# A change to a kernel

A Trainium2 kernel in Tile for eight cores. Each change is traced through the code before it is run; then its result is given, and at the end why.

## The inputs

From the reference program:

~~~python
kernel_name = 'mk_seq_preln_d1_jaxref_r8_926a77'
~~~

The reference program's inputs, by name, type and shape, before any split over the cores:

~~~text
L0_attn_hidden_states: bfloat16 [8, 512, 256]
L0_attn_wq: bfloat16 [256, 256]
L0_attn_wk: bfloat16 [256, 256]
L0_attn_wv: bfloat16 [256, 256]
L0_attn_wo: bfloat16 [256, 256]
L0_attn_rel_pos: bfloat16 [127, 8]
L0_ffn_w_gate_up: bfloat16 [2048, 256]
L0_ffn_w_proj: bfloat16 [256, 1024]
~~~

## The kernel

This version passes the check below.

~~~python
import math
import numpy as np
import ml_dtypes
import concourse.bass as bass
import concourse.tile as tile
from concourse import mybir
F32 = mybir.dt.float32
BF16 = mybir.dt.bfloat16
ALU = mybir.AluOpType
ACT = mybir.ActivationFunctionType
AX = mybir.AxisListType
ENG = mybir.EngineType
S = 512
D = 256
NH = 32
HD = 8
NJ = 8
SQ8 = math.sqrt(8.0)
KAPPA = 2.4
BAND = 252
ND = 4
BLOCKS = [(0, 256), (256, 128), (384, 128)]
GROUP = [list(range(8))]
def input_shard_spec():
    ax = ("core_a", "core_b", "hbm")
    return {
        "L0_attn_hidden_states": (ax, None, None),
        "L0_ffn_w_gate_up": (ax, None),
        "L0_ffn_w_proj": (None, ax),
    }
def _constants():
    q = np.arange(512)
    kc = np.zeros((128, 512), np.float32)
    sm = np.zeros((16, 640), np.float32)
    f = np.zeros((128, 388), np.float32)
    for g in range(4):
        kc[32 * g + 8:32 * g + 16] = -2.0
        kc[32 * g + 16:32 * g + 24] = 1.0
        for r in range(2):
            for c in range(4):
                kc[32 * g + 24 + 4 * r + c] = (q // 128) == c
    for kind in range(2):
        for r in range(2):
            for c in range(4):
                p = 8 * kind + 4 * r + c
                for g in range(4):
                    sm[p, 32 * g + 24 + 4 * r + c] = 1.0
                sm[p, 128:640] = (q < c * 128 - 62) if kind == 0 else (q > c * 128 + 189)
                f[p, 0] = float(r == 1)
                f[p, 1] = 1.0 if r == 0 else -1.0
    eye = np.concatenate([np.eye(128), np.eye(128)[::-1], kc], axis=1)
    f[:, 2] = np.where((np.arange(128) % 32) // 8 == 1, 0.0, -3e38)
    j = np.arange(380)
    f[np.clip(252 - j, 0, 126), 8 + j] = 1.0
    bf = ml_dtypes.bfloat16
    return sm.astype(bf), eye.astype(bf), f
def kernel(tc, ins, outs):
    nc = tc.nc
    V, A, T, G = nc.vector, nc.scalar, nc.tensor, nc.gpsimd
    x_in = ins["L0_attn_hidden_states"]
    out = outs[0]
    sm_np, eye_np, cf_np = _constants()
    sm_d = nc.inline_tensor(sm_np, name="csm")
    eye_d = nc.inline_tensor(eye_np, name="ceye")
    cf_d = nc.inline_tensor(cf_np, name="cf32")
    scrc_d = nc.inline_tensor(np.broadcast_to(eye_np[None, :, 256:768], (4, 128, 512)).copy(), name="cscr")
    scr_k = nc.dram_tensor("scr_k", [4, 128, S], BF16)
    scr_q = nc.dram_tensor("scr_q", [4, 128, S], BF16)
    brow_d = nc.dram_tensor("brow_scratch", [1, 384], BF16)
    with (
        tc.sbuf_pool(name="persist", bufs=1) as pp,
        tc.sbuf_pool(name="work", bufs=2) as wk,
        tc.sbuf_pool(name="epool", bufs=16) as ep,
        tc.psum_pool(name="ps_s", bufs=2) as ps,
        tc.psum_pool(name="ps_v", bufs=1) as pv,
        tc.psum_pool(name="ps_m", bufs=3) as pm,
        tc.manual_schedule(engines={ENG.PE, ENG.DVE, ENG.Activation, ENG.Pool, ENG.SP}),
    ):
        x = pp.tile([128, 4, D], BF16, name="x")
        wraw = {}
        def load_x(h):
            nc.sync.dma_start(out=x[:, 2 * h:2 * h + 2, :],
                              in_=x_in[0, 256 * h:256 * h + 256, :].rearrange("(t p) d -> p t d", p=128))
        def load_w(n, e):
            wraw[n] = pp.tile([128, 2, D], BF16, name="raw_" + n)
            e.dma_start(out=wraw[n][:], in_=ins["L0_attn_" + n][:, :].rearrange("(c p) d -> p c d", p=128))
        eye = pp.tile([128, 768], BF16, name="eye")
        cf = pp.tile([128, 388], F32, name="cf_sb")
        sm = pp.tile([16, 640], BF16, name="sm")
        rp = pp.tile([127, HD], BF16, name="rp")
        rp16 = pp.tile([16, HD], BF16, name="rp16")
        rpa = ins["L0_attn_rel_pos"][:, :]
        load_w("wk", nc.scalar)
        load_x(0)
        nc.scalar.dma_start(out=eye[:, 0:128], in_=eye_d[:, 0:128])
        load_w("wq", nc.sync)
        load_x(1)
        nc.sync.dma_start(out=rp16[0:8, :], in_=bass.AP(rpa.tensor, 126 * HD, [[0, 8], [1, HD]]))
        nc.sync.dma_start(out=rp16[8:16, :], in_=bass.AP(rpa.tensor, 0, [[0, 8], [1, HD]]))
        nc.sync.dma_start(out=cf[:, 0:8], in_=cf_d[:, 0:8])
        nc.sync.dma_start(out=sm[:], in_=sm_d[:, :])
        nc.sync.dma_start(out=eye[:, 128:768], in_=eye_d[:, 128:768])
        nc.sync.dma_start(out=rp[:], in_=ins["L0_attn_rel_pos"][:, :])
        nc.sync.dma_start(out=cf[:, 8:388], in_=cf_d[:, 8:388])
        load_w("wv", nc.sync)
        load_w("wo", nc.sync)
        wg = pp.tile([128, 2, D], BF16, name="wg")
        nc.sync.dma_start(out=wg[:], in_=ins["L0_ffn_w_gate_up"][:, :].rearrange("(c p) d -> p c d", p=128))
        wpj = pp.tile([128, 2, 128], BF16, name="wpj")
        nc.sync.dma_start(out=wpj[:], in_=ins["L0_ffn_w_proj"][:, :].rearrange("(c p) d -> p c d", p=128))
        ident = eye[:, 0:128]
        flip = eye[:, 128:256]
        kconst = eye[:, 256:768]
        lim = cf[:, 2:3]
        wz = pp.tile([128, 512], BF16, name="wz")
        V.memset(wz[:], 0.0)
        def warm(n):
            for _ in range(n):
                p = pv.tile([128, 512], F32, name="v")
                T.matmul(p[:], wz[:, 0:128], wz[:], start=True, stop=True)
        wqT = pp.tile([128, 2, ND, 4, 32], BF16, name="wqT")
        wkT = pp.tile([128, 2, ND, 4, 32], BF16, name="wkT")
        V.memset(wkT[:].bitcast(F32), 0.0)
        V.memset(wqT[:].bitcast(F32), 0.0)
        neghalf = pp.tile([128, 4], F32, name="neghalf")
        G.memset(neghalf[:], -0.5)
        half = pp.tile([128, 2], F32, name="half")
        G.memset(half[:], 0.5)
        erow = pp.tile([1, 384], BF16, name="erow")
        G.memset(erow[:], 0.0)
        vaug = pp.tile([128, 4, NH, 32], BF16, name="vaug")
        G.memset(vaug[:].rearrange("p t h d -> p (t h d)").bitcast(F32), 0.0)
        ones = pp.tile([128, 1], BF16, name="ones")
        def ln_stats(src, n, pre):
            st = wk.tile([128, n, 6], F32, name=pre + "st")
            mv = wk.tile([128, n, 2], F32, name=pre + "mv")
            ve = wk.tile([128, n], F32, name=pre + "ve")
            for t in range(n):
                V.bn_stats(out=st[:, t, :], in_=src[:, t, :])
            for t in range(n):
                V.bn_aggr(out=mv[:, t, :], in_=st[:, t, :])
            V.tensor_scalar(out=ve[:], in0=mv[:, :, 1], scalar1=1e-5, scalar2=None, op0=ALU.add)
            return mv, ve
        def ln_pow(ve, n, pre):
            rs = wk.tile([128, n], F32, name=pre + "rs")
            G.tensor_tensor(out=rs[:], in0=ve[:], in1=neghalf[:, 0:n], op=ALU.pow)
            return rs
        def ln_norm(src, n, dst, mv, rs):
            for t in range(n):
                V.tensor_scalar(out=dst[:, t, :], in0=src[:, t, :], scalar1=mv[:, t, 0:1],
                                scalar2=rs[:, t:t + 1], op0=ALU.subtract, op1=ALU.mult)
        def wtr(src):
            p = pm.tile([128, 2, D], BF16, name="m")
            for c in range(2):
                for o in range(2):
                    T.transpose(p[:, c, o * 128:(o + 1) * 128], src[:, o, c * 128:(c + 1) * 128], ident)
            return p
        def pad_copy(p, dst, o):
            A.copy(out=dst[:, :, :, :, o:o + 8].rearrange("p c j g d -> p c (j g) d"),
                   in_=p[:, :, 0:32 * ND].rearrange("p c (n d) -> p c n d", d=8))
        warm(8)
        xn = pp.tile([128, 4, D], BF16, name="xn")
        xnT = pp.tile([128, 2, S], BF16, name="xnT")
        sqs = wk.tile([128, 2, D], F32, name="sqs")
        kn = pp.tile([128, 2], F32, name="kn")
        for c in range(2):
            A.activation(out=sqs[:, c, :], in_=wraw["wk"][:, c, :], func=ACT.Square, accum_out=kn[:, c:c + 1])
        mv0, ve0 = ln_stats(x[:, 0:2, :], 2, "a")
        rs0 = ln_pow(ve0, 2, "a")
        G.tensor_tensor(out=kn[:], in0=kn[:], in1=half[:], op=ALU.pow)
        mv1, ve1 = ln_stats(x[:, 2:4, :], 2, "a")
        rs1 = ln_pow(ve1, 2, "a")
        G.memset(vaug[:, :, :, 8:9], 1.0)
        G.memset(ones[:], 1.0)
        fr = pp.tile([16, 1], F32, name="fr")
        V.tensor_reduce(out=fr[:], in_=rp16[:], axis=AX.X, op=ALU.add)
        V.tensor_scalar(out=fr[:], in0=fr[:], scalar1=SQ8 / HD, scalar2=None, op0=ALU.mult)
        ln_norm(x[:, 0:2, :], 2, xn[:, 0:2, :], mv0, rs0)
        fh = pp.tile([16, 1], BF16, name="fh")
        V.tensor_copy(out=fh[:], in_=fr[:])
        wqs = pp.tile([128, 2, D], BF16, name="raw_wqs")
        for c in range(2):
            V.tensor_scalar(out=wqs[:, c, :], in0=wraw["wq"][:, c, :], scalar1=kn[:, c:c + 1], scalar2=KAPPA,
                            op0=ALU.mult, op1=ALU.mult)
        fb = pp.tile([16, 1], F32, name="fb")
        V.tensor_tensor(out=fb[:], in0=fh[:], in1=cf[0:16, 1:2], op=ALU.mult)
        fs = pp.tile([16, 1], F32, name="fs")
        V.scalar_tensor_tensor(out=fs[:], in0=fr[:], scalar=cf[0:16, 0:1], in1=fb[:], op0=ALU.mult, op1=ALU.add)
        selT = pp.tile([16, 128], BF16, name="selT")
        V.tensor_scalar(out=selT[:], in0=sm[:, 0:128], scalar1=fs[:], scalar2=None, op0=ALU.mult)
        dense = pp.tile([128, 3, 2, 128], BF16, name="dense")
        pwk = wtr(wraw["wk"])
        pad_copy(pwk, wkT, 0)
        pwq = wtr(wraw["wq"])
        pad_copy(pwq, wqT, 0)
        def xtrans(h):
            xp = ps.tile([128, 2, 256], BF16, name="s")
            for t in range(2):
                for c in range(2):
                    T.transpose(xp[:, c, t * 128:(t + 1) * 128], xn[:, 2 * h + t, c * 128:(c + 1) * 128], ident)
            V.tensor_copy(out=xnT[:, :, 256 * h:256 * h + 256], in_=xp[:])
        warm(2)
        xtrans(0)
        ln_norm(x[:, 2:4, :], 2, xn[:, 2:4, :], mv1, rs1)
        pwqs = wtr(wqs)
        pad_copy(pwqs, wqT, 8)
        pad_copy(pwqs, wqT, 16)
        qconst = pp.tile([128, S], BF16, name="qconst")
        pqc = ps.tile([128, S], F32, name="s")
        T.matmul(pqc[:], selT[:], sm[:, 128:640], start=True, stop=True)
        A.copy(out=qconst[:], in_=pqc[:])
        A.copy(out=dense[:, 0], in_=pwk[:, :, 128:256])
        A.copy(out=dense[:, 1], in_=pwq[:, :, 128:256])
        A.copy(out=dense[:, 2], in_=pwqs[:, :, 128:256])
        warm(1)
        qa = [pp.tile([128, S], BF16, name=f"qa{j}") for j in range(NJ)]
        ka = [pp.tile([128, S], BF16, name=f"ka{j}") for j in range(NJ)]
        qd = pp.tile([128, 4, S], BF16, name="qd")
        nc.sync.dma_start(out=scr_k[:, :, :], in_=scrc_d[:, :, :])
        def proj_mm(j, isq, lo, n):
            w = (wqT if isq else wkT)
            p = pm.tile([128, n], F32, name="m")
            for c in range(2):
                T.matmul(p[:], w[:, c, j, :, :].rearrange("p g d -> p (g d)"), xnT[:, c, lo:lo + n],
                         start=(c == 0), stop=(c == 1))
            return p
        def proj_ev(p, j, isq, lo, n):
            if isq:
                V.scalar_tensor_tensor(out=qa[j][:, lo:lo + n], in0=p[:], scalar=lim, in1=qconst[:, lo:lo + n],
                                       op0=ALU.max, op1=ALU.add)
            else:
                V.tensor_tensor(out=ka[j][:, lo:lo + n], in0=p[:], in1=kconst[:, lo:lo + n], op=ALU.add)
        band = pp.tile([128, BAND], BF16, name="band")
        bandr = pp.tile([128, BAND], BF16, name="bandr")
        wvT = pp.tile([128, 2, D], BF16, name="wvT")
        woT = pp.tile([128, 2, D], BF16, name="woT")
        ctxn = pp.tile([128, 4, D], BF16, name="ctxn")
        rcs = pp.tile([128, 4, NJ, 4, 1], F32, name="rcs")
        h1 = pp.tile([128, 4, D], F32, name="h1")
        wall = pp.tile([128, 8, 768], BF16, name="wall")
        class Grp:
            pass
        units = []
        for b, (q0, Q) in enumerate(BLOCKS):
            for j in range(NJ):
                g = Grp()
                g.b, g.q0, g.Q, g.j, g.es = b, q0, Q, j, {}
                nch = 512 // Q
                for cp in range(4 // nch):
                    for gp in range(2):
                        units.append((g, gp, [cp * nch + k for k in range(nch)]))
                g.last = len(units) - 1
        NU = len(units)
        stiles = {}
        def qk(u, dummy=0):
            g, gp, cs = units[u]
            sp = ps.tile([128, 2, len(cs), g.Q], F32, name="s")
            if dummy:
                spf = sp[:].rearrange("p a b q -> p (a b q)")
                T.matmul(spf[:, 0:dummy], wz[:, 0:128], wz[:, 0:dummy], start=True, stop=True)
            for ci, c in enumerate(cs):
                for gg in range(2):
                    h = gp * 2 + gg
                    T.matmul(sp[:, gg, ci, :], ka[g.j][32 * h:32 * h + 32, c * 128:(c + 1) * 128],
                             qa[g.j][32 * h:32 * h + 32, g.q0:g.q0 + g.Q], start=True, stop=True,
                             tile_position=(32 * h, 0))
            stiles[u] = sp
        def expu(u):
            g, gp, cs = units[u]
            e = ep.tile([128, 2, len(cs), g.Q], BF16, name="e")
            A.activation(out=e[:], in_=stiles.pop(u)[:], func=ACT.Exp, scale=1.0 / SQ8)
            for ci, c in enumerate(cs):
                g.es[gp, c] = (e, ci)
        def bandu(u):
            g, gp, cs = units[u]
            e = g.es[gp, cs[0]][0]
            for ci, c in enumerate(cs):
                lo, hi = max(g.q0, c * 128 - 62), min(g.q0 + g.Q, c * 128 + 190)
                if lo < hi:
                    xo = lo - (c * 128 - 62)
                    ee = e[:, :, ci, lo - g.q0:hi - g.q0]
                    eng = G if hi - lo < 100 else V
                    eng.tensor_tensor(out=ee, in0=ee, in1=band[:, None, xo:xo + hi - lo].broadcast_to([128, 2, hi - lo]),
                                      op=ALU.mult)
        def pvc(g, c):
            if c == 0:
                g.po = pv.tile([128, g.Q], F32, name="v")
            for hh in range(4):
                e, ci = g.es[hh // 2, c]
                T.matmul(g.po[32 * hh:32 * hh + 32, :], vaug[:, c, 4 * g.j + hh, :], e[:, hh % 2, ci, :],
                         start=(c == 0), stop=(c == 3), tile_position=(0, 32 * hh))
            if c == 3:
                g.cu = wk.tile([128, g.Q], BF16, name="cu")
                V.tensor_copy(out=g.cu[:], in_=g.po[:])
        def ctx_t(g):
            ntt = g.Q // 128
            g.pt = pm.tile([128, ntt, 4, 32], BF16, name="m")
            for t in range(ntt):
                T.transpose(g.pt[:, t, :, :].rearrange("p g d -> p (g d)"), g.cu[:, t * 128:(t + 1) * 128], ident)
        def ctx_n(g):
            ntt, t0 = g.Q // 128, g.q0 // 128
            rc = rcs[:, t0:t0 + ntt, g.j, :, :]
            V.reciprocal(out=rc, in_=g.pt[:, :, :, 8:9])
            V.tensor_tensor(out=ctxn[:, t0:t0 + ntt, g.j * 32:(g.j + 1) * 32].rearrange("p t (g d) -> p t g d", g=4),
                            in0=g.pt[:, :, :, 0:8], in1=rc.broadcast_to([128, ntt, 4, 8]), op=ALU.mult)
        def scr_rows(t, off):
            return bass.AP(t, off * S, [[32 * S, 16], [S, 8], [1, S]])
        def dense_mm(i):
            p = pm.tile([128, S], F32, name="m")
            for c in range(2):
                T.matmul(p[:], dense[:, i, c, :], xnT[:, c, :], start=(c == 0), stop=(c == 1))
            return p
        def dense_ev(p, i):
            V.tensor_copy(out=qd[:, i, :], in_=p[:])
            if i == 2:
                V.tensor_scalar(out=qd[:, 3, :], in0=qd[:, 2, :], scalar1=0.0, scalar2=None, op0=ALU.max)
            for src, dst, off in {0: [(0, scr_k, 0)], 1: [(1, scr_q, 0)], 2: [(2, scr_q, 16), (3, scr_q, 8)]}[i]:
                nc.sync.dma_start(out=scr_rows(dst, off), in_=qd[:, src, :])
            if i != 1:
                for j in range(ND, NJ):
                    nc.sync.dma_start(out=(ka if i == 0 else qa)[j][:], in_=(scr_k if i == 0 else scr_q)[j - ND, :, :])
        def qkproj():
            nc.sync.dma_start(out=bass.AP(scr_q, 24 * S, [[S, 8], [32 * S, 16], [1, S]]),
                              in_=qconst[24:32, None, :].broadcast_to([8, 16, S]))
            seq = [(j, isq) for j in range(1, ND) for isq in (False, True)]
            ev = None
            for j, isq in seq:
                if ev:
                    proj_ev(*ev)
                ev = (proj_mm(j, isq, 0, 512), j, isq, 0, 512)
                yield 1024
            proj_ev(*ev)
            ev = None
            for i in (1, 2, 0):
                if ev:
                    dense_ev(*ev)
                ev = (dense_mm(i), i)
                yield 1024
            dense_ev(*ev)
            yield 0
        def vproj():
            ev = None
            for t in range(5):
                if ev:
                    V.tensor_copy(out=vaug[:, t - 1, :, 0:8], in_=ev[:].rearrange("p (h d) -> p h d", d=8))
                if t < 4:
                    ev = pm.tile([128, D], F32, name="m")
                    for c in range(2):
                        T.matmul(ev[:], xnT[:, c, t * 128:(t + 1) * 128], wvT[:, c, :], start=(c == 0), stop=(c == 1))
                    yield 512
            yield 0
        def ffn_weights():
            q_ = {}
            for nm, src, n in (("g", wg, 512), ("p", wpj, 256)):
                ng = n // 64
                w3 = src[:].rearrange("p c (g e) -> p (c g) e", e=64)
                sm_ = wk.tile([128, ng], F32, name="qsm")
                V.tensor_reduce(out=sm_[:], in_=w3, axis=AX.X, op=ALU.add, apply_absolute_value=True)
                yield 0
                sc = wk.tile([128, ng], BF16, name="qsc")
                V.tensor_scalar(out=sc[:], in0=sm_[:], scalar1=1.0 / 64, scalar2=None, op0=ALU.mult)
                V.tensor_scalar(out=sc[:], in0=sc[:], scalar1=1e-8, scalar2=None, op0=ALU.max)
                hp = wk.tile([128, ng], F32, name="qhp")
                V.tensor_scalar(out=hp[:], in0=sc[:], scalar1=0.5, scalar2=None, op0=ALU.mult)
                hn = wk.tile([128, ng], F32, name="qhn")
                V.tensor_scalar(out=hn[:], in0=sc[:], scalar1=-0.5, scalar2=None, op0=ALU.mult)
                yield 0
                ma = wk.tile([128, ng, 64], BF16, name="qma")
                mb = wk.tile([128, ng, 64], BF16, name="qmb")
                bc = lambda t: t[:].rearrange("p (g o) -> p g o", o=1).broadcast_to([128, ng, 64])
                V.tensor_tensor(out=ma[:], in0=w3, in1=bc(hp), op=ALU.is_gt)
                yield 0
                V.tensor_tensor(out=mb[:], in0=w3, in1=bc(hn), op=ALU.is_lt)
                yield 0
                G.tensor_tensor(out=ma[:], in0=ma[:], in1=mb[:], op=ALU.subtract)
                yield 0
                G.tensor_tensor(out=ma[:], in0=ma[:], in1=bc(sc), op=ALU.mult)
                yield 0
                G.tensor_tensor(out=mb[:], in0=ma[:], in1=w3, op=ALU.subtract)
                yield 0
                wq = wk.tile([128, ng, 64], BF16, name="qw" + nm)
                G.tensor_tensor(out=wq[:], in0=w3, in1=mb[:], op=ALU.add)
                yield 0
                q_[nm] = wq[:].rearrange("p g e -> p (g e)")
            yield 0
            yield 0
            pk = pp.tile([128, 768], BF16, name="pk")
            p = pm.tile([128, 768], BF16, name="m")
            for c in range(2):
                for o in range(2):
                    T.transpose(p[:, c * 256 + o * 128:c * 256 + (o + 1) * 128],
                                q_["g"][:, o * 256 + c * 128:o * 256 + (c + 1) * 128], ident)
            for o in range(2):
                T.transpose(p[:, 512 + o * 128:512 + (o + 1) * 128], q_["p"][:, o * 128:(o + 1) * 128], ident)
            yield 768
            V.tensor_copy(out=pk[:], in_=p[:])
            with tc.collective(replica_groups=GROUP, shared_outs=[wall[:]], sems=1) as cc:
                (recv,) = cc.sems
                inc = cc.remote_dma_broadcast_einops(wall[:], pk[:], remote_sem=recv, repeat="R p f -> S p R f")
                cc.wait_inc(recv, inc, acquire=[wall[:]])
            yield 0
            p = wtr(wraw["wo"])
            yield 512
            V.tensor_copy(out=woT[:], in_=p[:])
            yield 0
        def post(b):
            q0, Q = BLOCKS[b]
            ntt, t0 = Q // 128, q0 // 128
            cT = wk.tile([128, 2, Q], BF16, name="cT")
            p = pm.tile([128, 2, Q], BF16, name="m")
            for t in range(ntt):
                for c in range(2):
                    T.transpose(p[:, c, t * 128:(t + 1) * 128], ctxn[:, t0 + t, c * 128:(c + 1) * 128], ident)
            yield 2 * Q
            V.tensor_copy(out=cT[:], in_=p[:])
            yield 0
            ao = pm.tile([128, ntt, D], F32, name="m")
            for t in range(ntt):
                for c in range(2):
                    T.matmul(ao[:, t, :], cT[:, c, t * 128:(t + 1) * 128], woT[:, c, :], start=(c == 0), stop=(c == 1))
            yield 4 * Q
            hh = h1[:, t0:t0 + ntt, :]
            V.tensor_tensor(out=hh, in0=ao[:], in1=x[:, t0:t0 + ntt, :], op=ALU.add)
            mv, ve = ln_stats(hh, ntt, "b")
            rs = ln_pow(ve, ntt, "b")
            yield 0
            yield 0
            hn = wk.tile([128, ntt, D], BF16, name="hn")
            ln_norm(hh, ntt, hn, mv, rs)
            yield 0
            hnT = wk.tile([128, 2, Q], BF16, name="hnT")
            p = pm.tile([128, 2, Q], BF16, name="m")
            for t in range(ntt):
                for c in range(2):
                    T.transpose(p[:, c, t * 128:(t + 1) * 128], hn[:, t, c * 128:(c + 1) * 128], ident)
            yield 2 * Q
            V.tensor_copy(out=hnT[:], in_=p[:])
            yield 0
            hT = wk.tile([128, 8, Q], BF16, name="hT")
            hs = wk.tile([128, 8, Q], BF16, name="hs")
            def act(i, gu):
                th = wk.tile([128, Q], F32, name="th")
                A.activation(out=th[:], in_=gu[:, 0, :], func=ACT.Tanh, scale=0.5)
                a = wk.tile([128, Q], F32, name="aa")
                V.scalar_tensor_tensor(out=a[:], in0=th[:], scalar=1.0, in1=gu[:, 0, :], op0=ALU.add, op1=ALU.mult)
                V.tensor_tensor(out=hT[:, i, :], in0=a[:], in1=gu[:, 1, :], op=ALU.mult)
                G.tensor_tensor(out=hs[:, i, :], in0=hT[:, i, :], in1=hT[:, i, :], op=ALU.mult)
            prev = None
            for i in range(9):
                if prev is not None:
                    act(i - 1, prev)
                if i < 8:
                    prev = pm.tile([128, 2, Q], F32, name="m")
                    for u in range(2):
                        for c in range(2):
                            T.matmul(prev[:, u, :],
                                     wall[:, u * 4 + i // 2, c * 256 + (i % 2) * 128:c * 256 + (i % 2) * 128 + 128],
                                     hnT[:, c, :], start=(c == 0), stop=(c == 1))
                    yield 4 * Q
            yield 0
            yp = pm.tile([128, ntt, D], F32, name="m")
            ss = pm.tile([128, ntt], F32, name="m")
            for t in range(ntt):
                for i in range(8):
                    T.matmul(yp[:, t, :], hT[:, i, t * 128:(t + 1) * 128], wall[:, i, 512:768], start=(i == 0), stop=(i == 7))
                    if i == 3:
                        yield 1024
                yield 1024
            for t in range(ntt):
                for i in range(8):
                    T.matmul(ss[:, t:t + 1], hs[:, i, t * 128:(t + 1) * 128], ones[:], start=(i == 0), stop=(i == 7))
            yield 0
            ms = wk.tile([128, ntt], F32, name="ms")
            V.tensor_scalar(out=ms[:], in0=ss[:], scalar1=1.0 / 1024, scalar2=4 * 1.1920929e-07, op0=ALU.mult, op1=ALU.add)
            rs = wk.tile([128, ntt], F32, name="rs2")
            G.tensor_tensor(out=rs[:], in0=ms[:], in1=neghalf[:, 0:ntt], op=ALU.pow)
            yield 0
            res = pp.tile([128, ntt * D], BF16, name=f"res{b}")
            for t in range(ntt):
                V.scalar_tensor_tensor(out=res[:, t * D:(t + 1) * D], in0=yp[:, t, :], scalar=rs[:, t:t + 1], in1=hh[:, t, :],
                                       op0=ALU.mult, op1=ALU.add)
            ga = pp.tile([128, 8, ntt * D], BF16, name=f"ga{b}")
            with tc.collective(replica_groups=GROUP, shared_outs=[ga[:]], sems=1) as cc:
                (recv,) = cc.sems
                inc = cc.remote_dma_broadcast_einops(ga[:], res[:], remote_sem=recv, repeat="R p f -> S p R f")
                cc.wait_inc(recv, inc, acquire=[ga[:]])
            for t in range(ntt):
                nc.sync.dma_start(
                    out=out[:, q0 + t * 128:q0 + (t + 1) * 128, :].rearrange("r p d -> p r d"),
                    in_=ga[:, :, t * D:(t + 1) * D])
            yield 0
        pk0 = proj_mm(0, False, 0, 256)
        proj_ev(pk0, 0, False, 0, 256)
        pq0 = proj_mm(0, True, 0, 256)
        proj_ev(pq0, 0, True, 0, 256)
        xtrans(1)
        qk(0)
        qk(1)
        pk1 = proj_mm(0, False, 256, 256)
        proj_ev(pk1, 0, False, 256, 256)
        pq1 = proj_mm(0, True, 256, 256)
        proj_ev(pq1, 0, True, 256, 256)
        def band_a():
            r = pp.tile([127, 1], F32, name="r")
            V.tensor_reduce(out=r[:], in_=rp[:], axis=AX.X, op=ALU.add)
            rrow = pm.tile([1, 380], F32, name="m")
            T.matmul(rrow[:], r[:], cf[0:127, 8:388], start=True, stop=True)
            A.activation(out=erow[:, 0:380], in_=rrow[:], func=ACT.Exp, scale=1.0 / HD)
            nc.sync.dma_start(out=brow_d[:, :], in_=erow[:])
            nc.sync.dma_start(out=bandr[:], in_=bass.AP(brow_d, 0, [[1, 128], [1, BAND]]))
        def band_b():
            bandp = pm.tile([128, BAND], F32, name="m")
            T.matmul(bandp[:], flip, bandr[:], start=True, stop=True)
            V.tensor_copy(out=band[:], in_=bandp[:])
        def wv_t():
            p = wtr(wraw["wv"])
            V.tensor_copy(out=wvT[:], in_=p[:])
        band_a()
        wv_t()
        def pull(gens):
            n = 0
            while gens:
                try:
                    n += next(gens[0])
                    return n
                except StopIteration:
                    gens.pop(0)
            return n
        fa, fb_, posts = [qkproj()], [vproj()], []
        sched = {}
        def at(u, fn):
            sched.setdefault(u, []).append(fn)
        pend = []
        WARMCOLS = 320
        BSTART = 4
        def finish_group(u, g):
            pvc(g, 3)
            at(u + 1, lambda: ctx_t(g))
            at(u + 2, lambda: ctx_n(g))
            if g.j == NJ - 1:
                at(u + 3, lambda: posts.append(post(g.b)))
        bq = 0
        u = 0
        while u < NU or pend or any(k >= u for k in sched):
            cols = 0
            if u < NU:
                expu(u)
            if u == BSTART:
                band_b()
            while u >= BSTART and bq < min(u, NU):
                bandu(bq)
                bq += 1
            if pend and pend[0][0] <= u:
                pend.pop(0)[1](u)
            for fn in sched.pop(u, []):
                fn()
            if u < 2 or u % 4 != 3:
                cols += pull(fa)
            if u >= 6 and not fb_ and u < 8:
                fb_.append(ffn_weights())
            cols += pull(fb_)
            if len(posts) > 1:
                pull(posts[1:2])
            cols += pull(posts)
            if u + 2 < NU:
                qk(u + 2, WARMCOLS - cols if cols < WARMCOLS - 128 else 0)
            if u < NU and u == units[u][0].last:
                g = units[u][0]
                if g.Q == 256:
                    s0 = u + 2
                    for c in range(3):
                        pend.append((s0 if g.j else u + 5, lambda u, g=g, c=c: pvc(g, c)))
                    pend.append((s0, lambda u, g=g: finish_group(u, g)))
                else:
                    pend.append((u + 2, lambda u, g=g: (pvc(g, 0), pvc(g, 1))))
                    pend.append((u + 3, lambda u, g=g: (pvc(g, 2), finish_group(u, g))))
            u += 1
        while fa or fb_ or posts:
            pull(fa)
            pull(fb_)
            pull(posts)
~~~

## The check

Each version is built for the chip and then run in the instruction-level simulator with its race detector on. The run must end, and the outputs must be finite and agree with the reference within bounds. A version can fail by a data race, a semaphore race, a deadlock, NaN or inf, wrong values, a read of memory that it has not written, or a refusal by the build. The simulator fills memory that was never written with NaN and refuses most reads of bytes that still belong to an earlier tile. Tile gives a tile its slot at its first write; tiles of one tag take their slots in the order in which the code first writes them, while other ready work may be reordered; a deadlock over slots is found when the kernel is built. The race detector takes semaphore waits and drains, with what follows from them, as order. Queue order serves between TensorE's matmuls and transposes, except in the row-tile case below; on another engine it does not order a compute instruction's write after an earlier compute instruction's read, whatever the distance. It also counts as data races, when nothing orders them, two engines on one PSUM bank and 32-partition quadrant, reads included; two matmuls from different row tiles of one tiling mode into one bank and quadrant; and two Pool instructions in which different Q7 cores both read or both write the same 16 partitions, the cores being counted from each operand's start partition. A wait on an engine's compute instruction covers its earlier compute instructions. Most reads of SBUF or PSUM bytes last written under another tensor's name are refused, padding included.

## Change 1, to the kernel above

~~~diff
--- before.py
+++ after.py
@@ -32,7 +32,7 @@
     q = np.arange(512)
     kc = np.zeros((128, 512), np.float32)
     sm = np.zeros((16, 640), np.float32)
-    f = np.zeros((128, 388), np.float32)
+    f = np.zeros((128, 8), np.float32)
     for g in range(4):
         kc[32 * g + 8:32 * g + 16] = -2.0
         kc[32 * g + 16:32 * g + 24] = 1.0
@@ -48,10 +48,11 @@
                 sm[p, 128:640] = (q < c * 128 - 62) if kind == 0 else (q > c * 128 + 189)
                 f[p, 0] = float(r == 1)
                 f[p, 1] = 1.0 if r == 0 else -1.0
-    eye = np.concatenate([np.eye(128), np.eye(128)[::-1], kc], axis=1)
+    j = np.arange(380)
+    sel = np.zeros((128, 380), np.float32)
+    sel[np.clip(252 - j, 0, 126), j] = 1.0
+    eye = np.concatenate([np.eye(128), np.eye(128)[::-1], kc, sel], axis=1)
     f[:, 2] = np.where((np.arange(128) % 32) // 8 == 1, 0.0, -3e38)
-    j = np.arange(380)
-    f[np.clip(252 - j, 0, 126), 8 + j] = 1.0
     bf = ml_dtypes.bfloat16
     return sm.astype(bf), eye.astype(bf), f
 def kernel(tc, ins, outs):
@@ -70,7 +71,7 @@
     with (
         tc.sbuf_pool(name="persist", bufs=1) as pp,
         tc.sbuf_pool(name="work", bufs=2) as wk,
-        tc.sbuf_pool(name="epool", bufs=16) as ep,
+        tc.sbuf_pool(name="epool", bufs=18) as ep,
         tc.psum_pool(name="ps_s", bufs=2) as ps,
         tc.psum_pool(name="ps_v", bufs=1) as pv,
         tc.psum_pool(name="ps_m", bufs=3) as pm,
@@ -84,24 +85,24 @@
         def load_w(n, e):
             wraw[n] = pp.tile([128, 2, D], BF16, name="raw_" + n)
             e.dma_start(out=wraw[n][:], in_=ins["L0_attn_" + n][:, :].rearrange("(c p) d -> p c d", p=128))
-        eye = pp.tile([128, 768], BF16, name="eye")
-        cf = pp.tile([128, 388], F32, name="cf_sb")
+        eye = pp.tile([128, 1148], BF16, name="eye")
+        cf = pp.tile([128, 8], F32, name="cf_sb")
         sm = pp.tile([16, 640], BF16, name="sm")
         rp = pp.tile([127, HD], BF16, name="rp")
         rp16 = pp.tile([16, HD], BF16, name="rp16")
         rpa = ins["L0_attn_rel_pos"][:, :]
         load_w("wk", nc.scalar)
         load_x(0)
-        nc.scalar.dma_start(out=eye[:, 0:128], in_=eye_d[:, 0:128])
+        nc.sync.dma_start(out=eye[:, 0:128], in_=eye_d[:, 0:128])
         load_w("wq", nc.sync)
         load_x(1)
+        nc.sync.dma_start(out=rp[:], in_=rpa)
+        nc.sync.dma_start(out=eye[:, 768:1148], in_=eye_d[:, 768:1148])
         nc.sync.dma_start(out=rp16[0:8, :], in_=bass.AP(rpa.tensor, 126 * HD, [[0, 8], [1, HD]]))
         nc.sync.dma_start(out=rp16[8:16, :], in_=bass.AP(rpa.tensor, 0, [[0, 8], [1, HD]]))
-        nc.sync.dma_start(out=cf[:, 0:8], in_=cf_d[:, 0:8])
+        nc.sync.dma_start(out=cf[:], in_=cf_d[:, :])
         nc.sync.dma_start(out=sm[:], in_=sm_d[:, :])
         nc.sync.dma_start(out=eye[:, 128:768], in_=eye_d[:, 128:768])
-        nc.sync.dma_start(out=rp[:], in_=ins["L0_attn_rel_pos"][:, :])
-        nc.sync.dma_start(out=cf[:, 8:388], in_=cf_d[:, 8:388])
         load_w("wv", nc.sync)
         load_w("wo", nc.sync)
         wg = pp.tile([128, 2, D], BF16, name="wg")
@@ -115,8 +116,8 @@
         wz = pp.tile([128, 512], BF16, name="wz")
         V.memset(wz[:], 0.0)
         def warm(n):
+            p = pv.tile([128, 512], F32, name="v")
             for _ in range(n):
-                p = pv.tile([128, 512], F32, name="v")
                 T.matmul(p[:], wz[:, 0:128], wz[:], start=True, stop=True)
         wqT = pp.tile([128, 2, ND, 4, 32], BF16, name="wqT")
         wkT = pp.tile([128, 2, ND, 4, 32], BF16, name="wkT")
@@ -129,7 +130,6 @@
         erow = pp.tile([1, 384], BF16, name="erow")
         G.memset(erow[:], 0.0)
         vaug = pp.tile([128, 4, NH, 32], BF16, name="vaug")
-        G.memset(vaug[:].rearrange("p t h d -> p (t h d)").bitcast(F32), 0.0)
         ones = pp.tile([128, 1], BF16, name="ones")
         def ln_stats(src, n, pre):
             st = wk.tile([128, n, 6], F32, name=pre + "st")
@@ -158,7 +158,7 @@
         def pad_copy(p, dst, o):
             A.copy(out=dst[:, :, :, :, o:o + 8].rearrange("p c j g d -> p c (j g) d"),
                    in_=p[:, :, 0:32 * ND].rearrange("p c (n d) -> p c n d", d=8))
-        warm(8)
+        warm(6)
         xn = pp.tile([128, 4, D], BF16, name="xn")
         xnT = pp.tile([128, 2, S], BF16, name="xnT")
         sqs = wk.tile([128, 2, D], F32, name="sqs")
@@ -168,51 +168,66 @@
         mv0, ve0 = ln_stats(x[:, 0:2, :], 2, "a")
         rs0 = ln_pow(ve0, 2, "a")
         G.tensor_tensor(out=kn[:], in0=kn[:], in1=half[:], op=ALU.pow)
-        mv1, ve1 = ln_stats(x[:, 2:4, :], 2, "a")
-        rs1 = ln_pow(ve1, 2, "a")
-        G.memset(vaug[:, :, :, 8:9], 1.0)
-        G.memset(ones[:], 1.0)
-        fr = pp.tile([16, 1], F32, name="fr")
-        V.tensor_reduce(out=fr[:], in_=rp16[:], axis=AX.X, op=ALU.add)
-        V.tensor_scalar(out=fr[:], in0=fr[:], scalar1=SQ8 / HD, scalar2=None, op0=ALU.mult)
+        r = pp.tile([127, 1], F32, name="r")
+        V.tensor_reduce(out=r[:], in_=rp[:], axis=AX.X, op=ALU.add)
+        st1 = wk.tile([128, 2, 6], F32, name="st1")
+        V.bn_stats(out=st1[:, 0, :], in_=x[:, 2, :])
+        rh = pp.tile([127, 2], BF16, name="rh")
+        V.tensor_copy(out=rh[:, 0:1], in_=r[:])
         ln_norm(x[:, 0:2, :], 2, xn[:, 0:2, :], mv0, rs0)
-        fh = pp.tile([16, 1], BF16, name="fh")
-        V.tensor_copy(out=fh[:], in_=fr[:])
+        V.tensor_tensor(out=rh[:, 1:2], in0=r[:], in1=rh[:, 0:1], op=ALU.subtract)
         wqs = pp.tile([128, 2, D], BF16, name="raw_wqs")
         for c in range(2):
             V.tensor_scalar(out=wqs[:, c, :], in0=wraw["wq"][:, c, :], scalar1=kn[:, c:c + 1], scalar2=KAPPA,
                             op0=ALU.mult, op1=ALU.mult)
-        fb = pp.tile([16, 1], F32, name="fb")
-        V.tensor_tensor(out=fb[:], in0=fh[:], in1=cf[0:16, 1:2], op=ALU.mult)
-        fs = pp.tile([16, 1], F32, name="fs")
-        V.scalar_tensor_tensor(out=fs[:], in0=fr[:], scalar=cf[0:16, 0:1], in1=fb[:], op0=ALU.mult, op1=ALU.add)
-        selT = pp.tile([16, 128], BF16, name="selT")
-        V.tensor_scalar(out=selT[:], in0=sm[:, 0:128], scalar1=fs[:], scalar2=None, op0=ALU.mult)
+        fr = pp.tile([16, 1], F32, name="fr")
+        V.tensor_reduce(out=fr[:], in_=rp16[:], axis=AX.X, op=ALU.add)
         dense = pp.tile([128, 3, 2, 128], BF16, name="dense")
         pwk = wtr(wraw["wk"])
         pad_copy(pwk, wkT, 0)
         pwq = wtr(wraw["wq"])
         pad_copy(pwq, wqT, 0)
-        def xtrans(h):
+        A.copy(out=dense[:, 0], in_=pwk[:, :, 128:256])
+        A.copy(out=dense[:, 1], in_=pwq[:, :, 128:256])
+        rrow = ps.tile([1, 380], F32, name="s")
+        for i in range(2):
+            T.matmul(rrow[:], rh[:, i:i + 1], eye[0:127, 768:1148], start=(i == 0), stop=(i == 1))
+        A.activation(out=erow[:, 0:380], in_=rrow[:], func=ACT.Exp, scale=1.0 / HD)
+        nc.sync.dma_start(out=brow_d[:, :], in_=erow[:])
+        bandr = pp.tile([128, BAND], BF16, name="bandr")
+        nc.sync.dma_start(out=bandr[:], in_=bass.AP(brow_d, 0, [[1, 128], [1, BAND]]))
+        def xtr_mm(h):
             xp = ps.tile([128, 2, 256], BF16, name="s")
             for t in range(2):
                 for c in range(2):
                     T.transpose(xp[:, c, t * 128:(t + 1) * 128], xn[:, 2 * h + t, c * 128:(c + 1) * 128], ident)
-            V.tensor_copy(out=xnT[:, :, 256 * h:256 * h + 256], in_=xp[:])
-        warm(2)
-        xtrans(0)
-        ln_norm(x[:, 2:4, :], 2, xn[:, 2:4, :], mv1, rs1)
+            return xp
+        xp0 = xtr_mm(0)
+        V.tensor_scalar(out=fr[:], in0=fr[:], scalar1=SQ8 / HD, scalar2=None, op0=ALU.mult)
+        V.tensor_copy(out=xnT[:, :, 0:256], in_=xp0[:])
+        warm(1)
         pwqs = wtr(wqs)
+        fh = pp.tile([16, 1], BF16, name="fh")
+        V.tensor_copy(out=fh[:], in_=fr[:])
+        V.bn_stats(out=st1[:, 1, :], in_=x[:, 3, :])
+        fb = pp.tile([16, 1], F32, name="fb")
+        V.tensor_tensor(out=fb[:], in0=fh[:], in1=cf[0:16, 1:2], op=ALU.mult)
+        mv1 = wk.tile([128, 2, 2], F32, name="mv1")
+        for t in range(2):
+            V.bn_aggr(out=mv1[:, t, :], in_=st1[:, t, :])
+        fs = pp.tile([16, 1], F32, name="fs")
+        V.scalar_tensor_tensor(out=fs[:], in0=fr[:], scalar=cf[0:16, 0:1], in1=fb[:], op0=ALU.mult, op1=ALU.add)
+        ve1 = wk.tile([128, 2], F32, name="ve1")
+        V.tensor_scalar(out=ve1[:], in0=mv1[:, :, 1], scalar1=1e-5, scalar2=None, op0=ALU.add)
+        rs1 = ln_pow(ve1, 2, "c")
+        selT = pp.tile([16, 128], BF16, name="selT")
+        V.tensor_scalar(out=selT[:], in0=sm[:, 0:128], scalar1=fs[:], scalar2=None, op0=ALU.mult)
         pad_copy(pwqs, wqT, 8)
         pad_copy(pwqs, wqT, 16)
+        G.memset(vaug[:].rearrange("p t h d -> p (t h d)").bitcast(F32), 0.0)
+        G.memset(vaug[:, :, :, 8:9], 1.0)
+        G.memset(ones[:], 1.0)
         qconst = pp.tile([128, S], BF16, name="qconst")
-        pqc = ps.tile([128, S], F32, name="s")
-        T.matmul(pqc[:], selT[:], sm[:, 128:640], start=True, stop=True)
-        A.copy(out=qconst[:], in_=pqc[:])
-        A.copy(out=dense[:, 0], in_=pwk[:, :, 128:256])
-        A.copy(out=dense[:, 1], in_=pwq[:, :, 128:256])
-        A.copy(out=dense[:, 2], in_=pwqs[:, :, 128:256])
-        warm(1)
         qa = [pp.tile([128, S], BF16, name=f"qa{j}") for j in range(NJ)]
         ka = [pp.tile([128, S], BF16, name=f"ka{j}") for j in range(NJ)]
         qd = pp.tile([128, 4, S], BF16, name="qd")
@@ -231,7 +246,6 @@
             else:
                 V.tensor_tensor(out=ka[j][:, lo:lo + n], in0=p[:], in1=kconst[:, lo:lo + n], op=ALU.add)
         band = pp.tile([128, BAND], BF16, name="band")
-        bandr = pp.tile([128, BAND], BF16, name="bandr")
         wvT = pp.tile([128, 2, D], BF16, name="wvT")
         woT = pp.tile([128, 2, D], BF16, name="woT")
         ctxn = pp.tile([128, 4, D], BF16, name="ctxn")
@@ -322,22 +336,17 @@
         def qkproj():
             nc.sync.dma_start(out=bass.AP(scr_q, 24 * S, [[S, 8], [32 * S, 16], [1, S]]),
                               in_=qconst[24:32, None, :].broadcast_to([8, 16, S]))
-            seq = [(j, isq) for j in range(1, ND) for isq in (False, True)]
+            steps = [("d", 1, False), ("d", 1, True), ("x", 0, 0), ("x", 1, 0), ("x", 2, 0)]
+            steps += [("d", j, isq) for j in range(2, ND) for isq in (False, True)]
             ev = None
-            for j, isq in seq:
+            for kind, a_, b_ in steps + [(None, 0, 0)]:
                 if ev:
-                    proj_ev(*ev)
-                ev = (proj_mm(j, isq, 0, 512), j, isq, 0, 512)
+                    ev()
+                if kind == "d":
+                    ev = (lambda p, j, q: lambda: proj_ev(p, j, q, 0, 512))(proj_mm(a_, b_, 0, 512), a_, b_)
+                elif kind == "x":
+                    ev = (lambda p, i: lambda: dense_ev(p, i))(dense_mm(a_), a_)
                 yield 1024
-            proj_ev(*ev)
-            ev = None
-            for i in (1, 2, 0):
-                if ev:
-                    dense_ev(*ev)
-                ev = (dense_mm(i), i)
-                yield 1024
-            dense_ev(*ev)
-            yield 0
         def vproj():
             ev = None
             for t in range(5):
@@ -491,32 +500,31 @@
             yield 0
         pk0 = proj_mm(0, False, 0, 256)
         proj_ev(pk0, 0, False, 0, 256)
+        pqc = ps.tile([128, S], F32, name="s")
+        T.matmul(pqc[:], selT[:], sm[:, 128:640], start=True, stop=True)
+        A.copy(out=qconst[:], in_=pqc[:])
+        A.copy(out=dense[:, 2], in_=pwqs[:, :, 128:256])
+        warm(1)
         pq0 = proj_mm(0, True, 0, 256)
         proj_ev(pq0, 0, True, 0, 256)
-        xtrans(1)
+        ln_norm(x[:, 2:4, :], 2, xn[:, 2:4, :], mv1, rs1)
         qk(0)
         qk(1)
+        xp1 = pm.tile([128, 2, 256], BF16, name="m")
+        for t in range(2):
+            for c in range(2):
+                T.transpose(xp1[:, c, t * 128:(t + 1) * 128], xn[:, 2 + t, c * 128:(c + 1) * 128], ident)
+        V.tensor_copy(out=xnT[:, :, 256:512], in_=xp1[:])
+        pwv = wtr(wraw["wv"])
+        V.tensor_copy(out=wvT[:], in_=pwv[:])
         pk1 = proj_mm(0, False, 256, 256)
         proj_ev(pk1, 0, False, 256, 256)
         pq1 = proj_mm(0, True, 256, 256)
         proj_ev(pq1, 0, True, 256, 256)
-        def band_a():
-            r = pp.tile([127, 1], F32, name="r")
-            V.tensor_reduce(out=r[:], in_=rp[:], axis=AX.X, op=ALU.add)
-            rrow = pm.tile([1, 380], F32, name="m")
-            T.matmul(rrow[:], r[:], cf[0:127, 8:388], start=True, stop=True)
-            A.activation(out=erow[:, 0:380], in_=rrow[:], func=ACT.Exp, scale=1.0 / HD)
-            nc.sync.dma_start(out=brow_d[:, :], in_=erow[:])
-            nc.sync.dma_start(out=bandr[:], in_=bass.AP(brow_d, 0, [[1, 128], [1, BAND]]))
         def band_b():
             bandp = pm.tile([128, BAND], F32, name="m")
             T.matmul(bandp[:], flip, bandr[:], start=True, stop=True)
             V.tensor_copy(out=band[:], in_=bandp[:])
-        def wv_t():
-            p = wtr(wraw["wv"])
-            V.tensor_copy(out=wvT[:], in_=p[:])
-        band_a()
-        wv_t()
         def pull(gens):
             n = 0
             while gens:
@@ -541,6 +549,7 @@
                 at(u + 3, lambda: posts.append(post(g.b)))
         bq = 0
         u = 0
+        acc = 0
         while u < NU or pend or any(k >= u for k in sched):
             cols = 0
             if u < NU:
@@ -550,30 +559,37 @@
             while u >= BSTART and bq < min(u, NU):
                 bandu(bq)
                 bq += 1
+            did_pv = False
             if pend and pend[0][0] <= u:
                 pend.pop(0)[1](u)
+                did_pv = True
             for fn in sched.pop(u, []):
                 fn()
-            if u < 2 or u % 4 != 3:
-                cols += pull(fa)
-            if u >= 6 and not fb_ and u < 8:
+            if u == 6:
                 fb_.append(ffn_weights())
-            cols += pull(fb_)
-            if len(posts) > 1:
-                pull(posts[1:2])
-            cols += pull(posts)
+            cols += pull(fa)
+            if not did_pv or u >= NU:
+                cols += pull(fb_)
+                cols += pull(posts)
+                cols += pull(posts)
+                if len(posts) > 1 or u >= NU:
+                    cols += pull(posts)
+            acc = acc - 600 + cols
+            acc = min(acc, 1200)
             if u + 2 < NU:
-                qk(u + 2, WARMCOLS - cols if cols < WARMCOLS - 128 else 0)
+                d = 0
+                if acc < -200:
+                    d = min(512, -acc // 64 * 64)
+                    acc += d
+                qk(u + 2, d)
             if u < NU and u == units[u][0].last:
                 g = units[u][0]
                 if g.Q == 256:
-                    s0 = u + 2
-                    for c in range(3):
-                        pend.append((s0 if g.j else u + 5, lambda u, g=g, c=c: pvc(g, c)))
-                    pend.append((s0, lambda u, g=g: finish_group(u, g)))
+                    s0 = u + 3
+                    pend.append((s0 if g.j else u + 5, lambda u, g=g: (pvc(g, 0), pvc(g, 1))))
+                    pend.append((s0 + 2, lambda u, g=g: (pvc(g, 2), finish_group(u, g))))
                 else:
-                    pend.append((u + 2, lambda u, g=g: (pvc(g, 0), pvc(g, 1))))
-                    pend.append((u + 3, lambda u, g=g: (pvc(g, 2), finish_group(u, g))))
+                    pend.append((u + 3, lambda u, g=g: (pvc(g, 0), pvc(g, 1), pvc(g, 2), finish_group(u, g))))
             u += 1
         while fa or fb_ or posts:
             pull(fa)
~~~

### Trace

1. The hunks in order.
 - `_constants`: `f` shrinks to 8 columns; the selector becomes bf16 columns 768:1148 of `eye`.
 - Pool `epool` goes from 16 to 18 bufs.
 - The `eye` and `cf` tiles change width, and the loads are reordered.
 - `warm` writes one `v` tile n times; `warm(8)` becomes `warm(6)`.
 - The `vaug` zero memset moves later on Pool.
 - The band row now uses `rh` (two bf16 parts) and `rrow` in tag `s`; `st1`, `mv1`, `ve1` are opened out.
 - `dense` copies, `pqc`, `xp1`, `pwv` and the second `ln_norm` are moved.
 - `qkproj` interleaves the dense steps before heads j=2,3.
 - The main loop changes: `did_pv`, unconditional `pull(fa)`, gated `pull(fb_)`, two or three `pull(posts)`, an `acc` filler, new `pend` times.

2. Constants. `sel[np.clip(252 - j, 0, 126), j] = 1.0` is `[128,380]`; 128+128+512+380 = 1148, which matches the tile and `eye[0:127, 768:1148]`. `kconst` remains 256:768, and `scrc_d` still slices `256:768`. The columns are loaded by three DMAs: 0:128, 128:768 and 768:1148. All bytes have a writer.

3. Is the band row legal? `rh[:, 0:1]` gets bf16 of `r`, and `rh[:, 1:2]` the remainder; both are written before the two matmuls. The pair accumulates into `rrow` with `start=(i == 0)`, one bank, 380 columns. The `bandr` read reaches element 127+251 = 378, inside 384. `erow` is zeroed by Pool and then written 0:380. This closes.

4. PSUM space: `s` has 2 slots of 4096 bytes (4 banks), `v` 1, `m` 3, so 8 banks as before.
 Tag `m` runs pwk, pwq, pwqs, pk0, pq0, xp1, pwv, pk1, pq1. pk0 needs pwk's slot, whose last reader `A.copy(out=dense[:, 0]...` now comes earlier. pwqs's slot is freed by the `dense[:, 2]` copy issued before `pq0`.
 Tag `s` runs rrow, xp0, pqc, qk(0), qk(1); each earlier reader is already issued. No cycle appears.

5. Pool order: `vaug` zero memset, then `vaug[:, :, :, 8:9]`, both from partition 0, so the same cores own the same partitions. Tile tracks the overlap and places the waits. The `vproj` copies come afterwards in the code.

6. Filler: `d = min(512, -acc // 64 * 64)`. At acc = -201 it is 192; the maximum is 512 columns, one bank of `spf`. `qk` then writes with `start=True`, so the filler values vanish. Row tiles gg=0 and gg=1 are 2048 bytes apart, in separate banks.

7. `epool`: group j's four units are used up by u = 4j+8 (group 0 by u=9), so about 10 slots are live at most, under 18. The extra 4 KiB is small, against about 1.5 KiB taken from `cf`.

8. `qkproj` against `qk`. Question: are `ka[j]` and `qa[j]` written before `qk` reads them? `pull` makes one `next` per call, and each trip of the generator first runs the previous `ev()`, then issues a matmul, then yields. `steps` is d1F, d1T, x0, x1, x2, d2F, d2T, d3F, d3T. By u:
 - u=0: matmul k1.
 - u=1: evacuate ka[1]; matmul q1.
 - u=2: evacuate qa[1]; matmul dense 0.
 - u=3: dense_ev 0; matmul dense 1.
 - u=4: dense_ev 1; matmul dense 2.
 - u=5: dense_ev 2; matmul k2.
 - u=6: evacuate ka[2]; matmul q2.
 - u=7: evacuate qa[2]; matmul k3.
 - u=8: evacuate ka[3]; u=9: evacuate qa[3].

 Block 0 has four units per j (nch = 2, two cp, two gp), so j=1 is units 4..7, j=2 is 8..11 and j=3 is 12..15. `qk(u + 2, d)` follows the pull. qk(4) runs at u=2, after qa[1]: good. qk(12) runs at u=10: good. qk(8) runs at u=6 and reads `qa[g.j][32 * h:32 * h + 32, g.q0:g.q0 + g.Q]` with g.j = 2, partitions 0..63, columns 0:256.

9. Does anything else write `qa[2]` by then? The pre-loop projections cover only j=0. The DMAs in `dense_ev` cover `range(ND, NJ)`, that is 4..7. The only writer is `proj_ev(p, 2, True, 0, 512)`, which is issued at u=7. There is a single `pull(fa)` per u and none before the loop. So the four matmuls of unit 8 are written in the code before any write of `qa[2]`. Dependencies follow code order, so the read gets no producer; the later write is only a write after that read. In the old code q2 was evacuated at u=5, because the dense steps came last. This does not close: it is a read of a tile never written.

10. `woT` gets the same question. `ffn_weights` is pulled only when `did_pv` is false. Its yields number 8 per weight, so 16, then two empty ones, the transposes (19), the collective (20), the `wo` transposes (21) and the `woT` copy (22). Pulls fall at u = 6, 7, 11, 13, ... 35, 39, 41: pv work takes u=8, 9, 10, then the even steps, and u=37 for group 8 (due at 36, behind group 7). By u=41 that is 2+13+2 = 17 pulls.

11. `post(0)`: group 7 finishes at u=36 (last 31, s0 = 34, plus 2), so it is appended at u=39. Two pulls there issue the transposes and the `cT` copy. At u=41 the third pull runs `T.matmul(ao[:, t, :], ..., woT[:, c, :], ...)`, when `woT` still lacks its copy. That is a second read before write, later than the first.

12. `vproj`: five pulls at u=0..4 fill `vaug` for t=0..3; `pvc` first runs at u=8. Band: at u=4 units 0..3 are multiplied, and each `pvc` comes at least three steps after its group's last unit. Both close.

13. Weighing. The read of `qa[2]` by qk(8) is fixed by the code order, independent of timing, and is met before the `woT` read. Since Tile gives a slot only at a first write, the build could object, or the NaN fill could surface as NaN; the plainest class is a read of memory never written. The forecast is failure by that read.

Verdict before the run: it reads memory that it has not written, or goes out of bounds (chance of passing: 3 in 100).

### Result

The version read memory that it had not written, or went out of bounds.

~~~text
concourse.bass_interp.WorkerFailure: Worker process crashed during simulation: 1 (exit code 1), 2 (exit code 1), 3 (exit code 1), 4 (exit code 1), 5 (exit code 1), 6 (exit code 1), 7 (exit code 1), 8 (exit code 1)
Worker 1 raised RuntimeError: Attempt to read data for sbuf tensor qa2_254 (id: 51) accessed memory that's uninitialized
(The other workers' errors are in this exception's `raised`, and on stderr.)
~~~

## Trying a fix

Steps 8 and 9 found it: `qa2_254` is `qa[2]`, read by unit 8 before its evacuation, because `steps` puts the dense items before j=2. The patch moves j=2 ahead and keeps them before j=3. Steps 10 and 11 found the same slip for `woT`: `pull(fb_)` must not skip PV steps.

~~~diff
--- before.py
+++ after.py
@@ -337,6 +337,6 @@
             nc.sync.dma_start(out=bass.AP(scr_q, 24 * S, [[S, 8], [32 * S, 16], [1, S]]),
                               in_=qconst[24:32, None, :].broadcast_to([8, 16, S]))
-            steps = [("d", 1, False), ("d", 1, True), ("x", 0, 0), ("x", 1, 0), ("x", 2, 0)]
-            steps += [("d", j, isq) for j in range(2, ND) for isq in (False, True)]
+            steps = [("d", j, isq) for j in (1, 2) for isq in (False, True)]
+            steps += [("x", 0, 0), ("x", 1, 0), ("x", 2, 0), ("d", 3, False), ("d", 3, True)]
             ev = None
             for kind, a_, b_ in steps + [(None, 0, 0)]:
@@ -569,6 +569,6 @@
                 fb_.append(ffn_weights())
             cols += pull(fa)
+            cols += pull(fb_)
             if not did_pv or u >= NU:
-                cols += pull(fb_)
                 cols += pull(posts)
                 cols += pull(posts)
~~~

`qa[2]` is evacuated at u=4 and qk(8) comes at u=6; `qa[3]` is evacuated at u=9 and qk(12) comes at u=10. The 22 pulls of `ffn_weights` now fall at u=6 to 27, before `post(0)` at u=39. Tag `m` holds at most three live tiles, at u=4 and at the end of a post. The remaining risk is a race in the reordered prologue that the crash hid. Chance of passing: 84 in 100.

The patched version passed the check.

The run confirms that both reads now follow their writes in the simulator; the patched version was not run on a chip. It cures the fault. The dense steps now start at u=4 instead of u=2, and `pull(fb_)` loses its gate on PV steps. That second hunk was tested with the first, so no run shows it was needed. "must not skip PV steps" is too strong: holding `posts` back until `woT` is written would also serve.

## Why change 1 failed

Tile takes dependencies in the order the code writes accesses, so a read needs its write earlier in that order; waits cannot supply a write that the code places later. In the earlier kernel all of `seq` preceded the dense loop. Although pulls were skipped at `u % 4 == 3`, q2 was evacuated at u=5, one step before qk(8).

A chip's result would be wrong as well: the matmuls would use whatever bytes lay there, giving wrong scores for two heads over two key chunks, for queries 0 to 255 (not run).

The trace in hindsight. Step 8 decided it with the table per `u`, and step 9 closed the other possible writers; both hold. Step 13's doubt, "the build could object", is settled: the build went through and the simulator refused the read.

The second fault of steps 10 and 11 also recounts: 17 pulls of `fb_` by u=41 against the 22 needed for the `woT` copy. The run stopped before it, so no run showed it.

To carry over. When steps of a generator pulled once per loop trip are reordered or gated, tabulate the trip at which each tile is written and compare it with the trip at which each consumer, such as the look-ahead `qk(u + 2, d)` or a second generator like `post`, first reads it; within one trip the order of the calls decides.
